# Output stores moved from the sync queue to the scalar queue, with the cross-batch waits and two semaphore baselines rearranged

A Trainium2 kernel in raw Bass, reviewed for correctness before it was run.

## The reference

~~~python
import numpy as np
import jax
import jax.numpy as jnp
def _softmax(x, axis=-1):
    return jax.nn.softmax(x, axis=axis)
def _gelu(x):
    return jax.nn.gelu(x, approximate=True)
def _silu(x):
    return jax.nn.silu(x)
def _sigmoid(x):
    return jax.nn.sigmoid(x)
def _layernorm(x, axis=-1, eps=1e-05):
    m = jnp.mean(x, axis=axis, keepdims=True)
    v = jnp.var(x, axis=axis, keepdims=True)
    return (x - m) / jnp.sqrt(v + eps)
def _scatter_add(tgt, idx, src, axis=0):
    return tgt.at[idx].add(src)
def _segment_sum(src, seg, n):
    return jax.ops.segment_sum(src, seg, n)
kernel_name = 'mk_recurrent_d1_jaxref_r8_84aeb4'
def setup_inputs(seed: int=0):
    np.random.seed(seed)
    _w = jnp.asarray
    def _L0_attn_setup():
        import jax, jax.numpy as jnp
        import numpy as np
        H = 512
        D = 1024
        N = 16
        K = 4
        R = 32
        BATCH = 1
        L = 256
        EPS = 1e-06
        def _rmsnorm(x, w):
            return x * jax.lax.rsqrt(jnp.mean(x * x, axis=-1, keepdims=True) + EPS) * w
        key = jax.random.key(seed)
        ks = jax.random.split(key, 10)
        s = 0.02
        return {'hidden_states': jax.random.normal(ks[0], (BATCH, L, H), jnp.float32), 'W_in': jax.random.normal(ks[1], (2 * D, H), jnp.float32) * s, 'conv_w': jax.random.normal(ks[2], (D, K), jnp.float32) * s, 'conv_b': jax.random.normal(ks[3], (D,), jnp.float32) * s, 'Wx': jax.random.normal(ks[4], (R + 2 * N, D), jnp.float32) * s, 'dt_ln_w': jnp.ones((R,), jnp.float32), 'b_ln_w': jnp.ones((N,), jnp.float32), 'c_ln_w': jnp.ones((N,), jnp.float32), 'Wdt': jax.random.normal(ks[5], (D, R), jnp.float32) * s, 'dt_bias': jax.random.normal(ks[6], (D,), jnp.float32) * s, 'A': -jnp.exp(jax.random.normal(ks[7], (D, N), jnp.float32) * 0.5), 'D_param': jnp.ones((D,), jnp.float32), 'W_out': jax.random.normal(ks[8], (H, D), jnp.float32) * s}
    _L0_attn_in = _L0_attn_setup()
    def _L0_ffn_setup():
        import jax, jax.numpy as jnp
        import numpy as np
        HIDDEN = 512
        INTER = 1376
        key = jax.random.key(seed)
        k0, k1, k2, k3 = jax.random.split(key, 4)
        scale_h = 1.0 / np.sqrt(HIDDEN)
        scale_i = 1.0 / np.sqrt(INTER)
        return {'x': jax.random.normal(k0, (4, 32, HIDDEN), dtype=jnp.float32), 'w_gate': jax.random.normal(k1, (INTER, HIDDEN), dtype=jnp.float32) * scale_h, 'w_up': jax.random.normal(k2, (INTER, HIDDEN), dtype=jnp.float32) * scale_h, 'w_down': jax.random.normal(k3, (HIDDEN, INTER), dtype=jnp.float32) * scale_i}
    _L0_ffn_in = _L0_ffn_setup()
    _d = {'L0_attn_hidden_states': _L0_attn_in['hidden_states'], 'L0_attn_W_in': _L0_attn_in['W_in'], 'L0_attn_conv_w': _L0_attn_in['conv_w'], 'L0_attn_conv_b': _L0_attn_in['conv_b'], 'L0_attn_Wx': _L0_attn_in['Wx'], 'L0_attn_dt_ln_w': _L0_attn_in['dt_ln_w'], 'L0_attn_b_ln_w': _L0_attn_in['b_ln_w'], 'L0_attn_c_ln_w': _L0_attn_in['c_ln_w'], 'L0_attn_Wdt': _L0_attn_in['Wdt'], 'L0_attn_dt_bias': _L0_attn_in['dt_bias'], 'L0_attn_A': _L0_attn_in['A'], 'L0_attn_D_param': _L0_attn_in['D_param'], 'L0_attn_W_out': _L0_attn_in['W_out'], 'L0_ffn_w_gate': _L0_ffn_in['w_gate'], 'L0_ffn_w_up': _L0_ffn_in['w_up'], 'L0_ffn_w_down': _L0_ffn_in['w_down']}
    _x0 = _d['L0_attn_hidden_states']
    _d['L0_attn_hidden_states'] = jax.random.normal(jax.random.fold_in(jax.random.key(seed), 1), (4, 512, 512), dtype=_x0.dtype)
    del _x0
    return _d
def reference(L0_attn_hidden_states, L0_attn_W_in, L0_attn_conv_w, L0_attn_conv_b, L0_attn_Wx, L0_attn_dt_ln_w, L0_attn_b_ln_w, L0_attn_c_ln_w, L0_attn_Wdt, L0_attn_dt_bias, L0_attn_A, L0_attn_D_param, L0_attn_W_out, L0_ffn_w_gate, L0_ffn_w_up, L0_ffn_w_down):
    def _L0_attn_ref(hidden_states, W_in, conv_w, conv_b, Wx, dt_ln_w, b_ln_w, c_ln_w, Wdt, dt_bias, A, D_param, W_out):
        import jax, jax.numpy as jnp
        import numpy as np
        H = 512
        D = 1024
        N = 16
        K = 4
        R = 32
        BATCH = 1
        L = 256
        EPS = 1e-06
        def _rmsnorm(x, w):
            return x * jax.lax.rsqrt(jnp.mean(x * x, axis=-1, keepdims=True) + EPS) * w
        proj = hidden_states @ W_in.T
        u, gate = jnp.split(proj, 2, axis=-1)
        x = jnp.transpose(u, (0, 2, 1))
        x = jax.lax.conv_general_dilated(x, conv_w[:, None, :], window_strides=(1,), padding=[(K - 1, 0)], dimension_numbers=('NCH', 'OIH', 'NCH'), feature_group_count=D)
        u = jax.nn.silu(jnp.transpose(x, (0, 2, 1)) + conv_b)
        ssm_p = u @ Wx.T
        dt, Bm, Cm = jnp.split(ssm_p, [R, R + N], axis=-1)
        dt = _rmsnorm(dt, dt_ln_w)
        Bm = _rmsnorm(Bm, b_ln_w)
        Cm = _rmsnorm(Cm, c_ln_w)
        delta = jax.nn.softplus(dt @ Wdt.T + dt_bias)
        def step(state, xs):
            d_t, B_t, C_t, u_t = xs
            dA = jnp.exp(d_t[..., None] * A)
            state = dA * state + (d_t * u_t)[..., None] * B_t[:, None, :]
            y_t = jnp.einsum('bdn,bn->bd', state, C_t)
            return (state, y_t)
        init = jnp.zeros((hidden_states.shape[0], D, N), hidden_states.dtype)
        xs = (jnp.swapaxes(delta, 0, 1), jnp.swapaxes(Bm, 0, 1), jnp.swapaxes(Cm, 0, 1), jnp.swapaxes(u, 0, 1))
        _, ys = jax.lax.scan(step, init, xs)
        y = jnp.swapaxes(ys, 0, 1) + u * D_param
        y = y * jax.nn.silu(gate)
        return y @ W_out.T
    def _L0_ffn_ref(x, w_gate, w_up, w_down):
        import jax, jax.numpy as jnp
        import numpy as np
        HIDDEN = 512
        INTER = 1376
        gate = jax.nn.silu(jnp.einsum('bsh,ih->bsi', x, w_gate))
        up = jnp.einsum('bsh,ih->bsi', x, w_up)
        return jnp.einsum('bsi,hi->bsh', gate * up, w_down)
    x = L0_attn_hidden_states
    xn = _layernorm(x, axis=-1)
    s = _L0_attn_ref(xn, L0_attn_W_in, L0_attn_conv_w, L0_attn_conv_b, L0_attn_Wx, L0_attn_dt_ln_w, L0_attn_b_ln_w, L0_attn_c_ln_w, L0_attn_Wdt, L0_attn_dt_bias, L0_attn_A, L0_attn_D_param, L0_attn_W_out)
    g = _silu(_L0_ffn_ref(xn, L0_ffn_w_gate, L0_ffn_w_up, L0_ffn_w_down))
    x = x + s * g
    return x
_drawn_inputs = setup_inputs
def setup_inputs(seed=0):
    import zlib
    import numpy as np
    out = dict(_drawn_inputs(seed))
    spreads = {'L0_attn_dt_ln_w': (1.0, 0.2),
     'L0_attn_b_ln_w': (1.0, 0.2),
     'L0_attn_c_ln_w': (1.0, 0.2),
     'L0_attn_D_param': (1.0, 0.2)}
    factors = {}
    for name, (base, spread) in spreads.items():
        noise = np.random.default_rng([zlib.crc32(name.encode()), seed]).standard_normal(out[name].shape)
        drawn = base * np.exp(spread * noise) if base else spread * noise
        out[name] = jnp.asarray(drawn.astype(out[name].dtype))
    for name, factor in factors.items():
        out[name] = (out[name] * factor).astype(out[name].dtype)
    return out
~~~

## The kernel before

This version passed the check below.

~~~python
import numpy as np
import concourse.bass as bass
from concourse import mybir
from concourse.alu_op_type import AluOpType as ALU
from contextlib import ExitStack
NB, T, H, D, N, R, KC, I = 4, 512, 512, 1024, 16, 32, 4, 1376
P = 128
KH, KD, KI, TC = H // P, D // P, -(-I // P), T // P
HF = 2
JH = KD // HF
JQ = 2
QH = JH // JQ
UNITS = N * HF
F = R + 2 * N
LN_EPS, RMS_EPS = 1e-5, 1e-6
WD_RING, B_RING, S_RING = 3, 4, 3
def build(nc, x, w_in, w_out, w_x, w_dt, conv_w, conv_b, dt_b, a_par, d_par, ln_w, w_gu, w_dn, ident_d, out):
    fp32 = mybir.dt.float32
    ACT = mybir.ActivationFunctionType
    AX = mybir.AxisListType
    ctx = ExitStack()
    with ctx:
        def sb(name, shape):
            return ctx.enter_context(nc.sbuf_tensor("sb_" + name, shape, fp32))
        def sem(name):
            return ctx.enter_context(nc.semaphore(name))
        wout = sb("wout", [P, KD, H])
        wx = sb("wx", [P, KD, F])
        wdt = sb("wdt", [R, D])
        cw = sb("cw", [P, KD, KC])
        cb = sb("cb", [P, KD])
        dtb = sb("dtb", [P, KD])
        apar = sb("apar", [P, KD, N])
        dpar = sb("dpar", [P, KD])
        lnw = sb("lnw", [P, F])
        ident = sb("ident", [P, P])
        half = sb("half", [P, 3 * TC])
        win = sb("win", [P, KH, D])
        wgu = sb("wgu", [P, 2, 2, KH, P])
        wdn = sb("wdn", [P, WD_RING, H])
        xnT = sb("xnT", [P, KH, T])
        u = sb("u", [P, KD, T])
        delta = sb("delta", [P, KD, T])
        v = sb("v", [P, KD, T])
        nrm = sb("nrm", [P, TC, F])
        dtB = sb("dtB", [R + N, T])
        bb = sb("bb", [P, B_RING, T])
        dA = sb("dA", [P, S_RING, JQ, T])
        dBu = sb("dBu", [P, S_RING, JQ, T])
        h = sb("h", [P, 2, JH, T])
        yT = sb("yT", [P, TC, D])
        gffn = sb("gffn", [P, TC, H])
        S = sb("S", [P, KI, T])
        stats = sb("stats", [P, TC, 6])
        mv = sb("mv", [P, 3, TC])
        rstd = sb("rstd", [P, 2, TC])
        ms = sb("ms", [P, 3, TC, 3])
        xt = S[:, 0:TC, :]
        acc_r = [S[:, 4 + r, :] for r in range(2)]
        tmp_r = [S[:, 6 + r, :] for r in range(2)]
        ssm = S[:, 10, 0:TC * F].rearrange("p (c f) -> p c f", f=F)
        sg_r = [S[:, r, :] for r in range(2)]
        xres = S[:, 4:4 + TC, :]
        o_r = [S[:, 8 + r, :] for r in range(2)]
        pj = [ctx.enter_context(nc.psum_tensor(f"pj{i}", [P, T], fp32)) for i in range(4)]
        hT = [ctx.enter_context(nc.psum_tensor(f"hT{i}", [P, T], fp32)) for i in range(TC)]
        b_dram = nc.dram_tensor("b_rows", [N, T], fp32, kind="Internal").ap()
        const_in = sem("const_in")
        init_done = sem("init_done")
        x_in = sem("x_in")
        win_in = sem("win_in")
        ln_stat = sem("ln_stat")
        ln_aggr = sem("ln_aggr")
        ln_var = sem("ln_var")
        ln_rstd = sem("ln_rstd")
        xn_done = sem("xn_done")
        xT_ps = sem("xT_ps")
        xT_done = sem("xT_done")
        u_ps = sem("u_ps")
        tap0_done = sem("tap0_done")
        tap_done = sem("tap_done")
        ue_done = sem("ue_done")
        ur_done = sem("ur_done")
        u_done = sem("u_done")
        ssm_ps = sem("ssm_ps")
        sq_done = sem("sq_done")
        ms_done = sem("ms_done")
        mse_done = sem("mse_done")
        rms_done = sem("rms_done")
        nm_done = sem("nm_done")
        nrm_done = sem("nrm_done")
        dtT_ps = sem("dtT_ps")
        dtT_done = sem("dtT_done")
        b_out = sem("b_out")
        b_in = [sem(f"b_in{r}") for r in range(B_RING)]
        z_ps = sem("z_ps")
        sp_done = sem("sp_done")
        lin_done = sem("lin_done")
        del_done = sem("del_done")
        v_done = sem("v_done")
        dA_done = sem("dA_done")
        dBu_done = sem("dBu_done")
        scan_done = sem("scan_done")
        hT_ps = sem("hT_ps")
        y_done = sem("y_done")
        wgu_in = [sem(f"wgu_in{r}") for r in range(2)]
        wdn_in = [sem(f"wdn_in{r}") for r in range(WD_RING)]
        fg_ps = sem("fg_ps")
        fu_ps = sem("fu_ps")
        fe_done = sem("fe_done")
        fr_done = sem("fr_done")
        fs_done = sem("fs_done")
        f_done = sem("f_done")
        dn_used = sem("dn_used")
        ge_done = sem("ge_done")
        gr_done = sem("gr_done")
        g_done = sem("g_done")
        gt_ps = sem("gt_ps")
        yb_ps = sem("yb_ps")
        gte_done = sem("gte_done")
        gtr_done = sem("gtr_done")
        sg_done = sem("sg_done")
        yu_done = sem("yu_done")
        yg_done = sem("yg_done")
        o_ps = sem("o_ps")
        og_done = sem("og_done")
        o_done = sem("o_done")
        xr_in = sem("xr_in")
        out_dma = [sem(f"out_dma{r}") for r in range(2)]
        consts = [(wout, w_out), (wx, w_x), (wdt, w_dt), (cw, conv_w), (cb, conv_b), (dtb, dt_b),
                  (apar, a_par), (dpar, d_par), (ident, ident_d)]
        N_CONST = 16 * (len(consts) + 1)
        def ffn_slots(i):
            first_down = 2 * KI
            if i < first_down:
                return i // 2, i % 2, []
            share = [first_down + (t * (UNITS - first_down)) // KI for t in range(KI)]
            return None, None, [t for t in range(KI) if share[t] == i]
        block = ctx.enter_context(nc.Block())
        @block.sync
        def _(sp):
            for dst, src in consts:
                sp.dma_start(dst[:], src).then_inc(const_in, 16)
            sp.dma_start(lnw[:, :], ln_w.partition_broadcast(P)).then_inc(const_in, 16)
            with sp.Fori(0, NB) as b:
                sp.wait_ge(yg_done, b * KD)
                sp.wait_ge(sg_done, b * KD)
                sp.dma_start(xt, x[bass.ds(b, 1), :, :].rearrange("o (c p) h -> p (o c) h", p=P)).then_inc(x_in, 16)
                sp.dma_start(win[:, :, :], w_in[0]).then_inc(win_in, 16)
                sp.wait_ge(dn_used, b * KI)
                for t in range(2):
                    sp.dma_start(wgu[:, t % 2], w_gu[t]).then_inc(wgu_in[t % 2], 16)
                for t in range(WD_RING):
                    sp.dma_start(wdn[:, t, :], w_dn[t]).then_inc(wdn_in[t], 16)
                sp.wait_ge(dtT_done, b + 1)
                sp.dma_start(b_dram, dtB[R:R + N, :]).then_inc(b_out, 16)
                sp.wait_ge(b_out, (b + 1) * 16)
                for n in range(B_RING):
                    sp.dma_start(bb[:, n, :], b_dram[n, :].partition_broadcast(P)).then_inc(b_in[n], 16)
                sp.wait_ge(u_ps, (b + 1) * KD)
                sp.dma_start(win[:, :, :], w_in[1]).then_inc(win_in, 16)
                for n in range(N):
                    if n + B_RING < N:
                        sp.wait_ge(dBu_done, b * UNITS * QH + (n + 1) * HF * QH)
                        m = n + B_RING
                        sp.dma_start(bb[:, m % B_RING, :], b_dram[m, :].partition_broadcast(P)).then_inc(b_in[m % B_RING], 16)
                    if n + 2 < KI:
                        sp.wait_ge(fu_ps, b * KI + n + 1)
                        sp.dma_start(wgu[:, n % 2], w_gu[n + 2]).then_inc(wgu_in[n % 2], 16)
                for t in range(WD_RING, KI):
                    sp.wait_ge(dn_used, b * KI + t - WD_RING + 1)
                    sp.dma_start(wdn[:, t % WD_RING, :], w_dn[t]).then_inc(wdn_in[t % WD_RING], 16)
                sp.wait_ge(dn_used, (b + 1) * KI)
                sp.dma_start(xres, x[bass.ds(b, 1), :, :].rearrange("o (c p) h -> p (o c) h", p=P)).then_inc(xr_in, 16)
                for c in range(TC):
                    sp.wait_ge(o_done, b * TC + c + 1)
                    sp.dma_start(out[bass.ds(b, 1), c * P:(c + 1) * P, :].rearrange("o p h -> p (o h)"), o_r[c % 2]).then_inc(out_dma[c % 2], 16)
            for r in range(2):
                sp.wait_ge(out_dma[r], NB * TC * 8)
        @block.scalar
        def _(act):
            nc.scalar.preload_act_table_set("natural_log_exp_and_others")
            act.wait_ge(const_in, N_CONST)
            act.wait_ge(init_done, 3)
            with act.Fori(0, NB) as b:
                for k in range(KH):
                    act.wait_ge(xT_ps, b * KH + k + 1)
                    nc.scalar.copy(xnT[:, k, :], pj[k][:, :]).then_inc(xT_done, 1)
                for j in range(KD + 1):
                    if j < KD:
                        act.wait_ge(u_ps, b * KD + j + 1)
                        if j >= 2:
                            act.wait_ge(u_done, b * KD + j - 1)
                        nc.scalar.activation(acc_r[j % 2], pj[j % 4][:, :], ACT.Identity, bias=cb[:, j:j + 1],
                                             scale=cw[:, j, KC - 1:KC]).then_inc(tap0_done, 1)
                    if j > 0:
                        i = j - 1
                        act.wait_ge(tap_done, (b * KD + i + 1) * (KC - 1))
                        nc.scalar.activation(tmp_r[i % 2], acc_r[i % 2], ACT.Exp, scale=-1.0).then_inc(ue_done, 1)
                        act.wait_ge(ue_done, b * 2 * KD + 2 * i + 1)
                        nc.scalar.activation(tmp_r[i % 2], tmp_r[i % 2], ACT.Identity, bias=1.0).then_inc(ue_done, 1)
                act.wait_ge(ssm_ps, b + 1)
                p_ssm = pj[0][:, 0:TC * F].rearrange("p (c f) -> p c f", f=F)
                nc.scalar.activation(nrm[:, :, :], p_ssm, ACT.Square).then_inc(sq_done, 1)
                nc.scalar.copy(ssm[:, :, :], p_ssm).then_inc(sq_done, 1)
                act.wait_ge(dtT_ps, b + 1)
                nc.scalar.copy(dtB[:, :], pj[1][0:R + N, :]).then_inc(dtT_done, 1)
                for j in range(KD):
                    act.wait_ge(z_ps, b * KD + j + 1)
                    if j >= 2:
                        act.wait_ge(del_done, b * KD + j - 1)
                    a = acc_r[j % 2]
                    k = b * 3 * KD + 3 * j
                    nc.scalar.activation(a, pj[j % 4][:, :], ACT.Abs, bias=dtb[:, j:j + 1]).then_inc(sp_done, 1)
                    act.wait_ge(sp_done, k + 1)
                    nc.scalar.activation(a, a, ACT.Exp, scale=-1.0).then_inc(sp_done, 1)
                    act.wait_ge(sp_done, k + 2)
                    nc.scalar.activation(a, a, ACT.Ln, bias=1.0).then_inc(sp_done, 1)
                def silu_den(dst, src, done, count):
                    nc.scalar.activation(dst, src, ACT.Exp, scale=-1.0).then_inc(done, 1)
                    act.wait_ge(done, count + 1)
                    nc.scalar.activation(dst, dst, ACT.Identity, bias=1.0).then_inc(done, 1)
                for i in range(UNITS):
                    n, hf = i // HF, i % HF
                    for q in range(QH):
                        s = i * QH + q
                        if i == 0:
                            act.wait_ge(del_done, b * KD + (q + 1) * JQ)
                        elif i == 1:
                            act.wait_ge(del_done, b * KD + JH + (q + 1) * JQ)
                        if s >= S_RING:
                            act.wait_ge(scan_done, b * UNITS * QH + s - S_RING + 1)
                        for e in range(JQ):
                            j = hf * JH + q * JQ + e
                            last = nc.scalar.activation(dA[:, s % S_RING, e, 1:T], delta[:, j, 1:T], ACT.Exp,
                                                        scale=apar[:, j, n:n + 1])
                        last.then_inc(dA_done, 1)
                    if i >= 2 and i % 2 == 0 and (i - 2) // 2 < KI:
                        t = (i - 2) // 2
                        act.wait_ge(fg_ps, b * KI + t + 1)
                        if t >= TC:
                            act.wait_ge(fs_done, b * KI + t - TC + 1)
                        silu_den(gffn[:, t % TC, :], pj[2 * t % 4][:, :], fe_done, b * 2 * KI + 2 * t)
                act.wait_ge(dn_used, (b + 1) * KI)
                for c in range(TC):
                    if c == 0:
                        act.wait_ge(fs_done, (b + 1) * KI)
                    silu_den(gffn[:, c, :], pj[c][:, :], ge_done, b * 2 * TC + 2 * c)
                for j in range(KD):
                    act.wait_ge(gt_ps, b * KD + j + 1)
                    if j >= 2:
                        act.wait_ge(yg_done, b * KD + j - 1)
                    silu_den(sg_r[j % 2], pj[j % 2][:, :], gte_done, b * 2 * KD + 2 * j)
        @block.gpsimd
        def _(pool):
            pool.wait_ge(init_done, 3)
            with pool.Fori(0, NB) as b:
                pool.wait_ge(ln_var, b + 1)
                nc.gpsimd.tensor_tensor(rstd[:, 1, :], rstd[:, 0, :], half[:, 0:TC], ALU.pow).then_inc(ln_rstd, 1)
                for j in range(KD):
                    pool.wait_ge(ur_done, b * KD + j + 1)
                    nc.gpsimd.tensor_tensor(u[:, j, :], acc_r[j % 2], tmp_r[j % 2], ALU.mult).then_inc(u_done, 1)
                pool.wait_ge(mse_done, (b + 1) * 2)
                nc.gpsimd.tensor_tensor(ms[:, 2].rearrange("p c g -> p (c g)"), ms[:, 1].rearrange("p c g -> p (c g)"),
                                        half[:, :], ALU.pow).then_inc(rms_done, 1)
                for j in range(KD):
                    pool.wait_ge(sp_done, b * 3 * KD + 3 * (j + 1))
                    pool.wait_ge(lin_done, b * KD + j + 1)
                    nc.gpsimd.tensor_tensor(delta[:, j, :], acc_r[j % 2], tmp_r[j % 2], ALU.add).then_inc(del_done, 1)
                    pool.wait_ge(del_done, b * KD + j + 1)
                    nc.gpsimd.tensor_tensor(v[:, j, :], delta[:, j, :], u[:, j, :], ALU.mult).then_inc(v_done, 1)
                pool.wait_ge(v_done, (b + 1) * KD)
                for i in range(UNITS):
                    n, hf = i // HF, i % HF
                    if hf == 0:
                        pool.wait_ge(b_in[n % B_RING], b * (N // B_RING) * 16 + (n // B_RING + 1) * 16)
                    for q in range(QH):
                        s = i * QH + q
                        j = hf * JH + q * JQ
                        if s >= S_RING:
                            pool.wait_ge(scan_done, b * UNITS * QH + s - S_RING + 1)
                        nc.gpsimd.tensor_tensor(dBu[:, s % S_RING, :, :], v[:, j:j + JQ, :],
                                                bb[:, n % B_RING, :].unsqueeze(1).to_broadcast([P, JQ, T]),
                                                ALU.mult).then_inc(dBu_done, 1)
                for j in range(KD):
                    pool.wait_ge(sg_done, b * KD + j + 1)
                    pool.wait_ge(yu_done, b * KD + j + 1)
                    nc.gpsimd.tensor_tensor(u[:, j, :], u[:, j, :], sg_r[j % 2], ALU.mult).then_inc(yg_done, 1)
                pool.wait_ge(xr_in, (b + 1) * 16)
                for c in range(TC):
                    pool.wait_ge(og_done, b * TC + c + 1)
                    nc.gpsimd.tensor_tensor(o_r[c % 2], o_r[c % 2], xres[:, c, :], ALU.add).then_inc(o_done, 1)
        @block.vector
        def _(dve):
            nc.vector.memset(half[:, :], -0.5).then_inc(init_done, 1)
            for e in range(JQ):
                nc.vector.memset(dA[:, :, e, 0:1], 0.0).then_inc(init_done, 1)
            dve.wait_ge(const_in, N_CONST)
            with dve.Fori(0, NB) as b:
                dve.wait_ge(x_in, (b + 1) * 16)
                for c in range(TC):
                    nc.vector.bn_stats(stats[:, c, :], xt[:, c, :]).then_inc(ln_stat, 1)
                dve.wait_ge(ln_stat, (b + 1) * TC)
                nc.vector.tensor_tensor(mv[:, 0, :], stats[:, :, 1], stats[:, :, 4], ALU.add).then_inc(ln_aggr, 1)
                nc.vector.tensor_tensor(mv[:, 1, :], stats[:, :, 1], stats[:, :, 4], ALU.subtract).then_inc(ln_aggr, 1)
                nc.vector.tensor_tensor(mv[:, 2, :], stats[:, :, 2], stats[:, :, 5], ALU.add).then_inc(ln_aggr, 1)
                dve.wait_ge(ln_aggr, b * 6 + 3)
                nc.vector.tensor_scalar(mv[:, 0, :], mv[:, 0, :], 0.5, None, ALU.mult).then_inc(ln_aggr, 1)
                nc.vector.tensor_tensor(mv[:, 1, :], mv[:, 1, :], mv[:, 1, :], ALU.mult).then_inc(ln_aggr, 1)
                nc.vector.tensor_scalar(mv[:, 2, :], mv[:, 2, :], 1.0 / H, LN_EPS, ALU.mult, ALU.add).then_inc(ln_aggr, 1)
                dve.wait_ge(ln_aggr, b * 6 + 6)
                nc.vector.scalar_tensor_tensor(out=rstd[:, 0, :], in0=mv[:, 1, :], scalar=0.25, in1=mv[:, 2, :],
                                               op0=ALU.mult, op1=ALU.add).then_inc(ln_var, 1)
                dve.wait_ge(ln_rstd, b + 1)
                for c in range(TC):
                    nc.vector.tensor_scalar(xt[:, c, :], xt[:, c, :], mv[:, 0, c:c + 1], rstd[:, 1, c:c + 1],
                                            ALU.subtract, ALU.mult).then_inc(xn_done, 1)
                for j in range(KD):
                    dve.wait_ge(u_ps, b * KD + j + 1)
                    for k in range(1, KC):
                        if k == 1:
                            dve.wait_ge(tap0_done, b * KD + j + 1)
                        else:
                            dve.wait_ge(tap_done, (b * KD + j) * (KC - 1) + k - 1)
                        nc.vector.scalar_tensor_tensor(
                            out=acc_r[j % 2][:, k:T], in0=pj[j % 4][:, 0:T - k], scalar=cw[:, j, KC - 1 - k:KC - k],
                            in1=acc_r[j % 2][:, k:T], op0=ALU.mult, op1=ALU.add).then_inc(tap_done, 1)
                    dve.wait_ge(ue_done, b * 2 * KD + 2 * (j + 1))
                    nc.vector.reciprocal(tmp_r[j % 2], tmp_r[j % 2]).then_inc(ur_done, 1)
                dve.wait_ge(sq_done, (b + 1) * 2)
                nc.vector.tensor_reduce(ms[:, 0, :, 0:1], nrm[:, :, 0:R], AX.X, ALU.add).then_inc(ms_done, 1)
                nc.vector.tensor_reduce(ms[:, 0, :, 1:3], nrm[:, :, R:F].rearrange("p c (g n) -> p c g n", n=N),
                                        AX.X, ALU.add).then_inc(ms_done, 1)
                dve.wait_ge(ms_done, (b + 1) * 2)
                nc.vector.tensor_scalar(ms[:, 1, :, 0:1], ms[:, 0, :, 0:1], 1.0 / R, RMS_EPS, ALU.mult, ALU.add).then_inc(mse_done, 1)
                nc.vector.tensor_scalar(ms[:, 1, :, 1:3], ms[:, 0, :, 1:3], 1.0 / N, RMS_EPS, ALU.mult, ALU.add).then_inc(mse_done, 1)
                dve.wait_ge(rms_done, b + 1)
                nc.vector.tensor_tensor(nrm[:, :, 0:R], ssm[:, :, 0:R], ms[:, 2, :, 0:1].to_broadcast([P, TC, R]),
                                        ALU.mult).then_inc(nm_done, 1)
                nc.vector.tensor_tensor(nrm[:, :, R:F].rearrange("p c (g n) -> p c g n", n=N),
                                        ssm[:, :, R:F].rearrange("p c (g n) -> p c g n", n=N),
                                        ms[:, 2, :, 1:3].unsqueeze(3).to_broadcast([P, TC, 2, N]),
                                        ALU.mult).then_inc(nm_done, 1)
                dve.wait_ge(nm_done, (b + 1) * 2)
                nc.vector.tensor_tensor(nrm[:, :, :], nrm[:, :, :], lnw[:, :].unsqueeze(1).to_broadcast([P, TC, F]),
                                        ALU.mult).then_inc(nrm_done, 1)
                for j in range(KD):
                    dve.wait_ge(z_ps, b * KD + j + 1)
                    dve.wait_ge(sp_done, b * 3 * KD + 3 * j + 1)
                    if j >= 2:
                        dve.wait_ge(del_done, b * KD + j - 1)
                    nc.vector.tensor_scalar(tmp_r[j % 2], pj[j % 4][:, :], dtb[:, j:j + 1], 0.0,
                                            ALU.add, ALU.max).then_inc(lin_done, 1)
                def add_state(i, c):
                    n, hf = i // HF, i % HF
                    y = yT[:, c, hf * JH * P:(hf + 1) * JH * P]
                    cn = nrm[:, c, R + N + n:R + N + n + 1]
                    dve.wait_ge(hT_ps, b * UNITS * TC + i * TC + c + 1)
                    if n == 0:
                        nc.vector.tensor_scalar(y, hT[c][:, :], cn, None, ALU.mult).then_inc(y_done, 1)
                    else:
                        dve.wait_ge(y_done, b * UNITS * TC + (i - HF) * TC + c + 1)
                        nc.vector.scalar_tensor_tensor(out=y, in0=hT[c][:, :], scalar=cn, in1=y,
                                                       op0=ALU.mult, op1=ALU.add).then_inc(y_done, 1)
                def ffn_tile(t):
                    g, up = pj[2 * t % 4], pj[(2 * t + 1) % 4]
                    dve.wait_ge(fe_done, b * 2 * KI + 2 * (t + 1))
                    nc.vector.reciprocal(gffn[:, t % TC, :], gffn[:, t % TC, :]).then_inc(fr_done, 1)
                    if t in (8, 9):
                        dve.wait_ge(out_dma[t % 2], b * TC * 8)
                    dve.wait_ge(fr_done, b * KI + t + 1)
                    nc.vector.tensor_tensor(S[:, t, :], g[:, :], gffn[:, t % TC, :], ALU.mult).then_inc(fs_done, 1)
                    dve.wait_ge(fu_ps, b * KI + t + 1)
                    dve.wait_ge(fs_done, b * KI + t + 1)
                    nc.vector.tensor_tensor(S[:, t, :], S[:, t, :], up[:, :], ALU.mult).then_inc(f_done, 1)
                for i in range(UNITS):
                    for q in range(QH):
                        s = i * QH + q
                        dve.wait_ge(dA_done, b * UNITS * QH + s + 1)
                        dve.wait_ge(dBu_done, b * UNITS * QH + s + 1)
                        if i >= 2 and q == 0:
                            dve.wait_ge(hT_ps, b * UNITS * TC + (i - 1) * TC)
                        nc.vector.tensor_tensor_scan(
                            h[:, i % 2, q * JQ:(q + 1) * JQ, :].rearrange("p j t -> p (j t)"),
                            dA[:, s % S_RING].rearrange("p j t -> p (j t)"),
                            dBu[:, s % S_RING].rearrange("p j t -> p (j t)"),
                            0.0, ALU.mult, ALU.add).then_inc(scan_done, 1)
                        if i > 0:
                            for c in range(q * TC // QH, (q + 1) * TC // QH):
                                add_state(i - 1, c)
                    if i >= 2 and i % 2 == 0 and (i - 2) // 2 < KI:
                        ffn_tile((i - 2) // 2)
                for c in range(TC):
                    add_state(UNITS - 1, c)
                for c in range(TC):
                    dve.wait_ge(ge_done, b * 2 * TC + 2 * (c + 1))
                    nc.vector.reciprocal(gffn[:, c, :], gffn[:, c, :]).then_inc(gr_done, 1)
                    dve.wait_ge(gr_done, b * TC + c + 1)
                    nc.vector.tensor_tensor(gffn[:, c, :], pj[c][:, :], gffn[:, c, :], ALU.mult).then_inc(g_done, 1)
                for j in range(KD):
                    dve.wait_ge(yb_ps, b * KD + j + 1)
                    nc.vector.scalar_tensor_tensor(out=u[:, j, :], in0=u[:, j, :], scalar=dpar[:, j:j + 1],
                                                   in1=pj[2 + j % 2][:, :], op0=ALU.mult, op1=ALU.add).then_inc(yu_done, 1)
                    dve.wait_ge(gte_done, b * 2 * KD + 2 * (j + 1))
                    nc.vector.reciprocal(sg_r[j % 2], sg_r[j % 2]).then_inc(gtr_done, 1)
                    dve.wait_ge(gtr_done, b * KD + j + 1)
                    nc.vector.tensor_tensor(sg_r[j % 2], pj[j % 2][:, :], sg_r[j % 2], ALU.mult).then_inc(sg_done, 1)
                for c in range(TC):
                    dve.wait_ge(o_ps, b * TC + c + 1)
                    if c >= 2:
                        dve.wait_ge(out_dma[c % 2], b * TC * 8 + c // 2 * 16)
                    nc.vector.tensor_tensor(o_r[c % 2], pj[c][:, :], gffn[:, c, :], ALU.mult).then_inc(og_done, 1)
        @block.tensor
        def _(pe):
            pe.wait_ge(const_in, N_CONST)
            with pe.Fori(0, NB) as b:
                pe.wait_ge(og_done, b * TC)
                for k in range(KH):
                    for c in range(TC):
                        if k == 0:
                            pe.wait_ge(xn_done, b * TC + c + 1)
                        last = nc.tensor.transpose(pj[k][:, c * P:(c + 1) * P], xt[:, c, k * P:(k + 1) * P], ident[:, :])
                    last.then_inc(xT_ps, 1)
                pe.wait_ge(xT_done, (b + 1) * KH)
                pe.wait_ge(win_in, b * 32 + 16)
                for j in range(KD):
                    if j >= 4:
                        pe.wait_ge(tap_done, (b * KD + j - 3) * (KC - 1))
                    for k in range(KH):
                        last = nc.tensor.matmul(pj[j % 4][:, :], win[:, k, j * P:(j + 1) * P], xnT[:, k, :],
                                                start=(k == 0), stop=(k == KH - 1))
                    last.then_inc(u_ps, 1)
                pe.wait_ge(u_done, (b + 1) * KD)
                for c in range(TC):
                    for j in range(KD):
                        last = nc.tensor.matmul(pj[0][:, c * F:(c + 1) * F], u[:, j, c * P:(c + 1) * P], wx[:, j, :],
                                                start=(j == 0), stop=(j == KD - 1))
                last.then_inc(ssm_ps, 1)
                pe.wait_ge(nrm_done, b + 1)
                for c in range(TC):
                    last = nc.tensor.matmul(pj[1][0:F, c * P:(c + 1) * P], nrm[:, c, :], ident[:, :], start=True, stop=True)
                last.then_inc(dtT_ps, 1)
                pe.wait_ge(dtT_done, b + 1)
                for j in range(KD):
                    if j >= 4:
                        pe.wait_ge(lin_done, b * KD + j - 3)
                    nc.tensor.matmul(pj[j % 4][:, :], wdt[:, j * P:(j + 1) * P], dtB[0:R, :],
                                     start=True, stop=True).then_inc(z_ps, 1)
                def ffn_part(t, part):
                    if part == 0:
                        pe.wait_ge(wgu_in[t % 2], b * 16 * ((KI + 1 - t % 2) // 2) + 16 * (t // 2 + 1))
                        if t < 2:
                            pe.wait_ge(lin_done, b * KD + 6 + 2 * t)
                        else:
                            pe.wait_ge(f_done, b * KI + t - 1)
                    for k in range(KH):
                        last = nc.tensor.matmul(pj[(2 * t + part) % 4][:, :], wgu[:, t % 2, part, k, :], xnT[:, k, :],
                                                start=(k == 0), stop=(k == KH - 1))
                    last.then_inc(fu_ps if part else fg_ps, 1)
                def ffn_down(t):
                    slot, turns = t % WD_RING, (KI + WD_RING - 1 - t % WD_RING) // WD_RING
                    pe.wait_ge(wdn_in[slot], b * 16 * turns + 16 * (t // WD_RING + 1))
                    pe.wait_ge(f_done, b * KI + (KI if t == 0 else t + 1))
                    for c in range(TC):
                        last = nc.tensor.matmul(pj[c][:, :], S[:, t, c * P:(c + 1) * P], wdn[:, slot, :],
                                                start=(t == 0), stop=(t == KI - 1))
                    last.then_inc(dn_used, 1)
                for i in range(UNITS):
                    pe.wait_ge(scan_done, b * UNITS * QH + (i + 1) * QH)
                    for c in range(TC):
                        if i > 0:
                            pe.wait_ge(y_done, b * UNITS * TC + (i - 1) * TC + c + 1)
                        for j in range(JH):
                            last = nc.tensor.transpose(hT[c][:, j * P:(j + 1) * P], h[:, i % 2, j, c * P:(c + 1) * P],
                                                       ident[:, :])
                        last.then_inc(hT_ps, 1)
                    t, part, downs = ffn_slots(i)
                    if t is not None:
                        ffn_part(t, part)
                    for t in downs:
                        ffn_down(t)
                pe.wait_ge(win_in, (b + 1) * 32)
                pe.wait_ge(y_done, (b + 1) * UNITS * TC)
                pe.wait_ge(g_done, (b + 1) * TC)
                for j in range(KD):
                    if j >= 2:
                        pe.wait_ge(sg_done, b * KD + j - 1)
                    for k in range(KH):
                        last = nc.tensor.matmul(pj[j % 2][:, :], win[:, k, j * P:(j + 1) * P], xnT[:, k, :],
                                                start=(k == 0), stop=(k == KH - 1))
                    last.then_inc(gt_ps, 1)
                    for c in range(TC):
                        last = nc.tensor.transpose(pj[2 + j % 2][:, c * P:(c + 1) * P], yT[:, c, j * P:(j + 1) * P],
                                                   ident[:, :])
                    last.then_inc(yb_ps, 1)
                pe.wait_ge(yg_done, (b + 1) * KD)
                for c in range(TC):
                    for j in range(KD):
                        last = nc.tensor.matmul(pj[c][:, :], u[:, j, c * P:(c + 1) * P], wout[:, j, :],
                                                start=(j == 0), stop=(j == KD - 1))
                    last.then_inc(o_ps, 1)
def kernel(**inputs):
    import concourse.bacc as bacc
    from concourse.bass_utils import run_bass_kernel_spmd
    def get(name):
        return np.asarray(inputs[name])
    def tiles(w):
        return np.ascontiguousarray(w.reshape(-1, P, w.shape[1]).transpose(1, 0, 2))
    def pad(w):
        return np.concatenate([w, np.zeros((KI * P - I, w.shape[1]), w.dtype)])
    w_in = get("L0_attn_W_in").T
    gate_up = [pad(get(f"L0_ffn_{n}")).T.reshape(KH, P, KI, P) for n in ("w_gate", "w_up")]
    arrays = {
        "x": get("L0_attn_hidden_states"),
        "w_in": np.stack([tiles(w_in[:, :D]), tiles(w_in[:, D:])]),
        "w_out": tiles(get("L0_attn_W_out").T),
        "w_x": tiles(get("L0_attn_Wx").T),
        "w_dt": get("L0_attn_Wdt").T,
        "conv_w": tiles(get("L0_attn_conv_w")),
        "conv_b": get("L0_attn_conv_b").reshape(KD, P).T,
        "dt_b": get("L0_attn_dt_bias").reshape(KD, P).T,
        "a_par": tiles(get("L0_attn_A")),
        "d_par": get("L0_attn_D_param").reshape(KD, P).T,
        "ln_w": np.concatenate([get("L0_attn_dt_ln_w"), get("L0_attn_b_ln_w"), get("L0_attn_c_ln_w")]),
        "w_gu": np.stack(gate_up).transpose(3, 2, 0, 1, 4),
        "w_dn": pad(get("L0_ffn_w_down").T).reshape(KI, P, H),
        "ident": np.eye(P, dtype=np.float32),
    }
    nc = bacc.Bacc("TRN2", target_bir_lowering=False, num_devices=1)
    args = []
    for name in arrays:
        arrays[name] = np.ascontiguousarray(arrays[name])
        args.append(nc.dram_tensor(name, arrays[name].shape, mybir.dt.float32, kind="ExternalInput").ap())
    out = nc.dram_tensor("out", (NB, T, H), mybir.dt.float32, kind="ExternalOutput").ap()
    build(nc, *args, out)
    r = run_bass_kernel_spmd(nc, [arrays], core_ids=[0])
    return r.results[0]["out"]
~~~

## The change

The change lets the sync queue prefetch the next batch's activations and weights while the current batch is still in its output projection. Output stores are issued from the scalar engine, which drains them before its next trip. Waits that are already implied by other waits are dropped. `yg_done` and `og_done` start from a credit of one, given by two small memsets, so their loop-entry waits always wait for a real increment.

~~~diff
--- before.py
+++ after.py
@@ -142,13 +142,11 @@
             for dst, src in consts:
                 sp.dma_start(dst[:], src).then_inc(const_in, 16)
             sp.dma_start(lnw[:, :], ln_w.partition_broadcast(P)).then_inc(const_in, 16)
             with sp.Fori(0, NB) as b:
-                sp.wait_ge(yg_done, b * KD)
-                sp.wait_ge(sg_done, b * KD)
+                sp.wait_ge(yg_done, 1 + b * KD)
                 sp.dma_start(xt, x[bass.ds(b, 1), :, :].rearrange("o (c p) h -> p (o c) h", p=P)).then_inc(x_in, 16)
                 sp.dma_start(win[:, :, :], w_in[0]).then_inc(win_in, 16)
-                sp.wait_ge(dn_used, b * KI)
                 for t in range(2):
                     sp.dma_start(wgu[:, t % 2], w_gu[t]).then_inc(wgu_in[t % 2], 16)
                 for t in range(WD_RING):
                     sp.dma_start(wdn[:, t, :], w_dn[t]).then_inc(wdn_in[t], 16)
@@ -171,13 +169,8 @@
                     sp.wait_ge(dn_used, b * KI + t - WD_RING + 1)
                     sp.dma_start(wdn[:, t % WD_RING, :], w_dn[t]).then_inc(wdn_in[t % WD_RING], 16)
                 sp.wait_ge(dn_used, (b + 1) * KI)
                 sp.dma_start(xres, x[bass.ds(b, 1), :, :].rearrange("o (c p) h -> p (o c) h", p=P)).then_inc(xr_in, 16)
-                for c in range(TC):
-                    sp.wait_ge(o_done, b * TC + c + 1)
-                    sp.dma_start(out[bass.ds(b, 1), c * P:(c + 1) * P, :].rearrange("o p h -> p (o h)"), o_r[c % 2]).then_inc(out_dma[c % 2], 16)
-            for r in range(2):
-                sp.wait_ge(out_dma[r], NB * TC * 8)
         @block.scalar
         def _(act):
             nc.scalar.preload_act_table_set("natural_log_exp_and_others")
             act.wait_ge(const_in, N_CONST)
@@ -248,10 +241,16 @@
                     silu_den(gffn[:, c, :], pj[c][:, :], ge_done, b * 2 * TC + 2 * c)
                 for j in range(KD):
                     act.wait_ge(gt_ps, b * KD + j + 1)
                     if j >= 2:
-                        act.wait_ge(yg_done, b * KD + j - 1)
+                        act.wait_ge(yg_done, 1 + b * KD + j - 1)
                     silu_den(sg_r[j % 2], pj[j % 2][:, :], gte_done, b * 2 * KD + 2 * j)
+                for c in range(TC):
+                    act.wait_ge(o_done, b * TC + c + 1)
+                    act.dma_start(out[bass.ds(b, 1), c * P:(c + 1) * P, :].rearrange("o p h -> p (o h)"),
+                                  o_r[c % 2]).then_inc(out_dma[c % 2], 16)
+                for r in range(2):
+                    act.wait_ge(out_dma[r], (b + 1) * TC * 8)
         @block.gpsimd
         def _(pool):
             pool.wait_ge(init_done, 3)
             with pool.Fori(0, NB) as b:
@@ -287,15 +286,17 @@
                     pool.wait_ge(yu_done, b * KD + j + 1)
                     nc.gpsimd.tensor_tensor(u[:, j, :], u[:, j, :], sg_r[j % 2], ALU.mult).then_inc(yg_done, 1)
                 pool.wait_ge(xr_in, (b + 1) * 16)
                 for c in range(TC):
-                    pool.wait_ge(og_done, b * TC + c + 1)
+                    pool.wait_ge(og_done, 1 + b * TC + c + 1)
                     nc.gpsimd.tensor_tensor(o_r[c % 2], o_r[c % 2], xres[:, c, :], ALU.add).then_inc(o_done, 1)
         @block.vector
         def _(dve):
             nc.vector.memset(half[:, :], -0.5).then_inc(init_done, 1)
             for e in range(JQ):
                 nc.vector.memset(dA[:, :, e, 0:1], 0.0).then_inc(init_done, 1)
+            nc.vector.memset(mv[:, :, :], 0.0).then_inc(yg_done, 1)
+            nc.vector.memset(mv[:, :, :], 0.0).then_inc(og_done, 1)
             dve.wait_ge(const_in, N_CONST)
             with dve.Fori(0, NB) as b:
                 dve.wait_ge(x_in, (b + 1) * 16)
                 for c in range(TC):
@@ -365,10 +366,8 @@
                 def ffn_tile(t):
                     g, up = pj[2 * t % 4], pj[(2 * t + 1) % 4]
                     dve.wait_ge(fe_done, b * 2 * KI + 2 * (t + 1))
                     nc.vector.reciprocal(gffn[:, t % TC, :], gffn[:, t % TC, :]).then_inc(fr_done, 1)
-                    if t in (8, 9):
-                        dve.wait_ge(out_dma[t % 2], b * TC * 8)
                     dve.wait_ge(fr_done, b * KI + t + 1)
                     nc.vector.tensor_tensor(S[:, t, :], g[:, :], gffn[:, t % TC, :], ALU.mult).then_inc(fs_done, 1)
                     dve.wait_ge(fu_ps, b * KI + t + 1)
                     dve.wait_ge(fs_done, b * KI + t + 1)
@@ -413,9 +412,9 @@
         @block.tensor
         def _(pe):
             pe.wait_ge(const_in, N_CONST)
             with pe.Fori(0, NB) as b:
-                pe.wait_ge(og_done, b * TC)
+                pe.wait_ge(og_done, 1 + b * TC)
                 for k in range(KH):
                     for c in range(TC):
                         if k == 0:
                             pe.wait_ge(xn_done, b * TC + c + 1)
@@ -492,9 +491,9 @@
                     for c in range(TC):
                         last = nc.tensor.transpose(pj[2 + j % 2][:, c * P:(c + 1) * P], yT[:, c, j * P:(j + 1) * P],
                                                    ident[:, :])
                     last.then_inc(yb_ps, 1)
-                pe.wait_ge(yg_done, (b + 1) * KD)
+                pe.wait_ge(yg_done, 1 + (b + 1) * KD)
                 for c in range(TC):
                     for j in range(KD):
                         last = nc.tensor.matmul(pj[c][:, :], u[:, j, c * P:(c + 1) * P], wout[:, j, :],
                                                 start=(j == 0), stop=(j == KD - 1))
~~~

## The check

The check is the build for the chip, then a run in the instruction-level simulator with its race detector on. The run must end, and the outputs must be finite and agree with the reference within bounds. The ways it can end:

A. it passes
B. a data race: two accesses to the same memory (SBUF, PSUM or DRAM) that nothing orders, a PSUM bank conflict among them
C. a semaphore race: a wait that different increments can meet, or an increment or clear that is not ordered with a wait and can change what the wait sees
D. deadlock or hang: instructions wait on each other for ever, whether the build finds the cycle, the simulator stops, or the run times out
E. NaN or inf turns up in an output or on the way
F. wrong values: finite, but they differ from the reference by more than the check allows
G. a read of memory that was never written or still holds another tile's data, or an access out of bounds
H. the build refuses the kernel: no space, an operand or instruction that the hardware rules do not allow, or a check of the builder such as low-precision accumulation
I. the chip stops the program with an error

## The review, before the run

**Credit of one.** `yg_done` and `og_done` each gain 1 before the loops, so every wait on them must shift.
- `yg_done` is waited on by sync (`1 + b * KD`), scalar (`1 + b * KD + j - 1`) and tensor (`1 + (b + 1) * KD`). All three are shifted.
- `og_done` is waited on by pool (`1 + b * TC + c + 1`) and tensor (`1 + b * TC`). Both are shifted.
- On trip 0 sync needs 1. The vector memset supplies it before `dve.wait_ge(const_in, N_CONST)`, so the start cannot block.

**Two incrementers of `yg_done`.** The vector engine adds one and pool adds eight per trip. Pool's first increment follows `sg_done`, which a later vector instruction raises, so the credit always comes first. No wait has two candidate increments.

**Early load of `xt` (S[:, 0:4]).** The earlier users are `sg_r` (rows 0 and 1) and the FFN tiles.
- Pool's `yg_done` increment follows its read of `sg_r` and its wait on `sg_done`, so dropping the `sg_done` wait loses nothing.
- Tensor's reads of the FFN tiles are covered by `sp.wait_ge(dn_used, (b + 1) * KI)` at the end of the previous sync trip. That also makes the removed `dn_used` wait redundant for `wgu` and `wdn`.

**Early load of `win`.** The last gate matmul precedes `gt_ps`, `gte_done`, `sg_done` and the last `yg_done`. Safe.

**`bb` and `b_dram` reuse.** Pool's last `dBu` precedes its `yg` work, and pool has waited on every `b_in`. Safe.

**`xres` (S[:, 4:8]) against `acc_r` and `tmp_r`.** Sync no longer waits for `o_done`, so the next trip can begin while pool is reading `xres`. The first writer of these rows in the next trip is scalar (tap 0, then Exp). Scalar has waited for all four `o_done` counts, and pool waited on `xr_in` before those. Vector taps wait on `tap0_done`. Safe.

**`o_r` (S[:, 8:10]).** The direct `out_dma` wait in `ffn_tile` for t = 8, 9 is gone.
- Vector still waits on `fe_done`. Scalar raises it only after `act.wait_ge(out_dma[r], (b + 1) * TC * 8)` of the previous trip.
- Each ring slot takes two stores per trip, 2 × 16 = 32 = TC * 8.
- Within a trip, c = 2 and 3 wait for `b * 32 + 16` before overwriting, so only one store per semaphore is in flight.

**PSUM.** Next-trip transposes into `pj` wait for `1 + b * TC`, meaning the credit plus every earlier `og` read. `gffn` and `u` reuse is ordered through scalar's `o_done` wait and tensor's program order.

**Deadlock.** Scalar waits on `o_done`, then pool on `og_done`, then vector on `o_ps`, then tensor on `yg_done`. Vector's c ≥ 2 wait needs the c − 2 store, which scalar issues right after `o_done` of c − 2. There is no cycle. The last trip's stores are drained inside the loop.

**Build.** Scalar may issue plain DMAs, the store pattern is unchanged, and no SBUF or semaphore is added. Numerics are untouched.

**Least trusted place.** `nc.vector.memset(mv[:, :, :], 0.0)` stands twice in a row with no wait between. Both write the same bytes on one engine, a write after write that no semaphore orders.
- The first real `mv` write waits for `ln_stat`. The four later `bn_stats` raise it, so both memsets are complete by then. The earlier kernel already relies on in-order completion through `last.then_inc(dA_done, 1)`.
- For the pair itself, the Trainium skill's PSUM page calls the vector queue strict FIFO. Its VectorE page reports stale data only for a same-engine read after write.
- Both memsets store zeros and nothing reads between them. A detector that demands a semaphore for any same-engine overlap would still report the pair, and the kernel has no other unguarded vector write pair to show which rule applies.

With the in-order reading, every dropped wait has a surviving path.

A 51%, B 36%, C 5%, D 2%, E 1%, F 1%, G 1%, H 2%, I 1%.

Forecast: A

## The result

The version failed with a data race.

~~~text
RaceCondition: Single-core race (core 0)
WRITE(sb_mv) without proper synchronization with prior op WRITE(sb_mv) which is DVE instruction #4, but this WRITE is only synchronized with DVE instructions through #0.
Prior Instruction I-1399 : DVE Memset out=[dt.float32@sb_mv_set:[[12, 128], [1, 12]]] mode=Const constant=0  update:S[yg_done]++1
Current Instruction I-1400 : DVE Memset out=[dt.float32@sb_mv_set:[[12, 128], [1, 12]]] mode=Const constant=0  update:S[og_done]++1
~~~

## The repair

A later version passed the same check. Against the failing version:

~~~diff
--- before.py
+++ after.py
@@ -294,8 +294,8 @@
             nc.vector.memset(half[:, :], -0.5).then_inc(init_done, 1)
             for e in range(JQ):
                 nc.vector.memset(dA[:, :, e, 0:1], 0.0).then_inc(init_done, 1)
-            nc.vector.memset(mv[:, :, :], 0.0).then_inc(yg_done, 1)
-            nc.vector.memset(mv[:, :, :], 0.0).then_inc(og_done, 1)
+            nc.vector.memset(mv[:, 0, :], 0.0).then_inc(yg_done, 1)
+            nc.vector.memset(mv[:, 1, :], 0.0).then_inc(og_done, 1)
             dve.wait_ge(const_in, N_CONST)
             with dve.Fori(0, NB) as b:
                 dve.wait_ge(x_in, (b + 1) * 16)
~~~

## Why

The fault is this pair, added before the vector loop:

`nc.vector.memset(mv[:, :, :], 0.0).then_inc(yg_done, 1)`
`nc.vector.memset(mv[:, :, :], 0.0).then_inc(og_done, 1)`

Both write all of `mv`. The tool prints the pattern `[[12, 128], [1, 12]]` for each: 128 partitions and 3 × TC = 12 elements. Nothing stands between the two lines, so the second write overlaps the first with no wait to order them.

The numbers in the message fit a count from one. The memset of `half` is the first vector instruction, and the two memsets of `dA` (JQ = 2) are the second and third. The first memset of `mv` is then the fourth, which is "DVE instruction #4". The vector engine has executed no wait before that point, since `dve.wait_ge(const_in, N_CONST)` comes after the pair. That fits "only synchronized with DVE instructions through #0", meaning none. The printed updates, `S[yg_done]++1` and `S[og_done]++1`, identify the two lines.

Each memset raises its own semaphore on completion, but the vector engine itself waits on neither before the second write. Standing in the same queue did not count as an order for the detector.

The three older setup memsets did not raise this. `half` is a separate buffer, and the `dA` memsets write different planes, `dA[:, :, e, 0:1]` for e = 0 and e = 1. The added pair is the only one in the vector setup that touches the same bytes twice.

The repair narrows the two targets to `mv[:, 0, :]` and `mv[:, 1, :]`. Per partition these are elements 0 to 3 and 4 to 7, so no byte is written by both. This removes the overlap itself; it does not hide it. Both lines still give one credit each, so every shifted wait stays correct.

`mv[:, 2, :]` is no longer zeroed, and this costs nothing. In each trip all three planes are first written by `tensor_tensor`, after `dve.wait_ge(ln_stat, (b + 1) * TC)`, and only then read. The memset values were never used; the two instructions serve only as carriers of the increments.

The passing run also shows which order the detector does accept. The first real write of `mv[:, 1, :]` follows its memset without any wait on `og_done` by the vector engine. What orders it is the wait on `ln_stat`, raised by `bn_stats` instructions later in the same queue. A wait on a later vector instruction therefore covered the earlier one, while no wait at all did not.

The rest of the change had no part in the failure: the output stores on the scalar queue, the dropped waits on `sg_done`, `dn_used` and `out_dma`, and the waits raised by one. The later version keeps them all and passed. Keeping both full-size memsets and putting `dve.wait_ge(yg_done, 1)` between them should also order the pair (not run).

## On a chip

No harm is to be expected from this pair: both instructions store zeros, and the code rewrites every plane of `mv` before reading it, so the order of the two writes cannot change a result. This rests on the code; the Trainium skill's page "VectorE: DVE Perf Modes" measures stale data for a same-engine read after write and gives no measurement for a write after write.

## The review in hindsight

The review named the exact pair as the least trusted place, gave a data race 36%, and still chose A.

The deciding step was "With the in-order reading, every dropped wait has a surviving path." The remark "The earlier kernel already relies on in-order completion through `last.then_inc(dA_done, 1)`" was made for the first real write of `mv`, and there it was right: a consumer waits on the last of several instructions, and the wait covers the earlier ones. It does not carry over to the memset pair, which has no wait at all.

For the pair itself, strict FIFO was read as enough of an order, and the lack of a report about write after write was taken as permission.

The review also said the kernel had no other unguarded vector write pair to show the rule. The code's guarded overlaps were still some evidence. The vector block waits on its own semaphore before it touches bytes it has just written: `dve.wait_ge(ln_aggr, b * 6 + 3)`, `dve.wait_ge(fr_done, b * KI + t + 1)`, and the `tap_done` wait between taps that rewrite `acc_r`. All three also read those bytes, so they do not settle the rule for a bare write after write. The older setup memsets avoid overlap by writing different planes of `dA`. Against that pattern the new pair was the exception, and outcome B as worded, two accesses "that nothing orders", makes no exception for one engine. Together these should have put B above A.

The tracing of the dropped waits and shifted counts agrees with the passing run.

## What to carry to other kernels

When an instruction is added only to raise a semaphore, check its write target as well as its count: two such writes by one engine to the same bytes (TensorE's matmuls and transposes aside) need a wait or an explicit drain between them, or separate targets, even with equal values. In this check, place in one queue did not order two overlapping vector writes, while a wait on a later vector instruction did cover an earlier one. If a kernel guards every overlap between its vector instructions with a wait, treat an unguarded one in a change as a race.
